# A change to a kernel

A Trainium2 kernel in raw Bass. Each change is traced through the code before it is run; then its result is given, and at the end why.

## The inputs

From the reference program:

~~~python
kernel_name = 'mk_macaron_d1_jaxref_r8_658e68'
_drawn_inputs = setup_inputs
def setup_inputs(seed: int=0):
    np.random.seed(seed)
    _w = jnp.asarray
    def _L0_attn_setup():
        import jax, jax.numpy as jnp
        import numpy as np
        D_MODEL = 128
        N_HEADS = 16
        HEAD_DIM = D_MODEL // N_HEADS
        SCALE = HEAD_DIM ** (-0.5)
        def apply_rotary(x):
            seq_len = x.shape[-2]
            freqs = 10000.0 ** (jnp.arange(0, HEAD_DIM, 2.0, dtype=jnp.float32) / HEAD_DIM)
            t = jnp.arange(seq_len, dtype=jnp.float32)
            angles = t[:, None] * freqs[None, :]
            sin = jnp.sin(angles)[None, None]
            cos = jnp.cos(angles)[None, None]
            x1, x2 = (x[..., ::2], x[..., 1::2])
            return jnp.concatenate([x1 * cos - x2 * sin, x2 * cos + x1 * sin], axis=-1)
        key = jax.random.key(seed)
        ks = jax.random.split(key, 5)
        B, T = (2, 256)
        std = D_MODEL ** (-0.5)
        return {'x': jax.random.normal(ks[0], (B, T, D_MODEL), dtype=jnp.float32), 'qkv_w': jax.random.normal(ks[1], (D_MODEL, 3 * D_MODEL), dtype=jnp.float32) * std, 'qkv_b': jnp.zeros((3 * D_MODEL,), dtype=jnp.float32), 'out_w': jax.random.normal(ks[2], (D_MODEL, D_MODEL), dtype=jnp.float32) * std, 'out_b': jnp.zeros((D_MODEL,), dtype=jnp.float32)}
    _L0_attn_in = _L0_attn_setup()
    def _L0_ffn_setup():
        import jax, jax.numpy as jnp
        import numpy as np
        B, T, C = (4, 256, 128)
        E, F, K = (8, 256, 2)
        key = jax.random.key(seed)
        k0, k1, k2, k3 = jax.random.split(key, 4)
        s = lambda d: 1.0 / np.sqrt(d)
        x = jax.random.normal(k0, (B, T, C), dtype=jnp.float32)
        Wr = jax.random.normal(k1, (E, C), dtype=jnp.float32) * s(C)
        W1 = jax.random.normal(k2, (E, 2 * F, C), dtype=jnp.float32) * s(C)
        W2 = jax.random.normal(k3, (E, C, F), dtype=jnp.float32) * s(F)
        return {'x': x, 'Wr': Wr, 'W1': W1, 'W2': W2}
    _L0_ffn_in = _L0_ffn_setup()
    _d = {'L0_attn_x': _L0_attn_in['x'], 'L0_attn_qkv_w': _L0_attn_in['qkv_w'], 'L0_attn_qkv_b': _L0_attn_in['qkv_b'], 'L0_attn_out_w': _L0_attn_in['out_w'], 'L0_attn_out_b': _L0_attn_in['out_b'], 'L0_ffn_Wr': _L0_ffn_in['Wr'], 'L0_ffn_W1': _L0_ffn_in['W1'], 'L0_ffn_W2': _L0_ffn_in['W2']}
    _x0 = _d['L0_attn_x']
    _d['L0_attn_x'] = jax.random.normal(jax.random.fold_in(jax.random.key(seed), 1), (4, 1024, 128), dtype=_x0.dtype)
    del _x0
    return _d
def setup_inputs(seed=0):
    import zlib
    import numpy as np
    out = dict(_drawn_inputs(seed))
    spreads = {'L0_attn_qkv_b': (0.0, 0.1), 'L0_attn_out_b': (0.0, 0.1)}
    factors = {}
    for name, (base, spread) in spreads.items():
        noise = np.random.default_rng([zlib.crc32(name.encode()), seed]).standard_normal(out[name].shape)
        drawn = base * np.exp(spread * noise) if base else spread * noise
        out[name] = jnp.asarray(drawn.astype(out[name].dtype))
    for name, factor in factors.items():
        out[name] = (out[name] * factor).astype(out[name].dtype)
    return out
~~~

## The kernel

This version passes the check below. Parts that the changes do not touch are left out, as marked.

~~~python
from contextlib import ExitStack
import numpy as np
import concourse.bass as bass
from concourse import mybir
F32 = mybir.dt.float32
BF16 = mybir.dt.bfloat16
F16 = mybir.dt.float16
U32 = mybir.dt.uint32
I32 = mybir.dt.int32
ALU = mybir.AluOpType
ACT = mybir.ActivationFunctionType
AX_X = mybir.AxisListType.X
P = 128
B, T, D = 4, 1024, 128
H, HD = 16, 8
E, F = 8, 256
N = B * T
EPS = 1e-5
# ... lines 19 to 22 left out
SCALE = float(HD) ** -0.5
CH = 512
TPC = CH // P
NCH = N // CH
CPB = T // CH
NH = B * H
KB = T // P
# ... lines 30 to 32 left out
GROUPS = len(K_PARTS)
STACK = GROUPS * HD
STORED = 16 * GROUPS * 2
ROWS = STACK + PARTS
HALF = 64
QUARTERS = 4
QW = T // QUARTERS
VW = 32
PIECE = H * CH // P
QSLOTS = 4
LAG = 2
PSLOTS = 8
HALVES = 2 * KB
MT_AT = 10
OUT_AT = 6
COPY_AT = 3
# ... lines 49 to 58 stand in the diff
def at_least(eng, sem, count):
    if isinstance(count, int) and count <= 0:
        return
    eng.wait_ge(sem, count)
class Banks:
    def __init__(self):
        self.key, self.row, self.out = ([{} for _ in range(QSLOTS)] for _ in range(3))
        self.key_user, self.row_user, self.out_user = ([{} for _ in range(QSLOTS)] for _ in range(3))
        ring, out = list(SCORE_BANKS), OUT_BANK
        user = {}
        for n in range(2 * QSLOTS):
            u = n % QSLOTS
            for i in range(HALVES):
# ... lines 72 to 76 left out
                if i == MT_AT:
                    self.row_user[u] = self.back(user.get(ring[0]), n)
                    self.row[u] = ring[0]
                    user[ring[0]] = ("row", n, 0)
# ... lines 81 to 85 left out
            if u == QSLOTS - 1:
                assert tuple(ring) == SCORE_BANKS and out == OUT_BANK, (ring, out)
# ... lines 88 to 90 left out
BANKS = Banks()
class Order:
    def __init__(self, eng, sem):
        self.eng, self.sem, self.base, self.k = eng, sem, 0, 0
    def start(self, base):
        self.base, self.k = base, 0
    def mark(self, ins):
        self.k += 1
        ins.then_inc(self.sem, 1)
    def wait(self):
        self.eng.wait_ge(self.sem, self.base + self.k)
    def then(self, ins):
        self.mark(ins)
        self.wait()
def steps(eng, count, per, body):
    rounds = count // per
# ... lines 107 to 113 left out
def build(nc, x_in, qkv_w, qkv_b, v_b, out_w, out_b, wr_t, w1_in, w2_t, cos_t, sin_t, out):
    q_stack = nc.dram_tensor("q_stack", (NH, STACK, T), BF16).ap()
    k_stack = nc.dram_tensor("k_stack", (NH, STACK, T), BF16).ap()
    rdens = nc.dram_tensor("rdens", (NCH, 2, H, QW), F32).ap()
    o_parts = nc.dram_tensor("o_parts", (NH, P, QW), F32).ap()
    with ExitStack() as ctx:
        def sb(name, shape, dt=F32):
            return ctx.enter_context(nc.sbuf_tensor(name, shape, dt))
        def sem(name):
            return ctx.enter_context(nc.semaphore(name))
# ... lines 124 to 132 left out
        wqkv = sb("wqkv", [P, 3, D])
        bqk = sb("bqk", [P, 2])
        bv = sb("bv", [P, D])
# ... lines 136 to 141 left out
        blank = sb("blank", [P, CH], BF16)
        expert_id = sb("expert_id", [P, E])
        X = sb("X", [P, N // P, D])
        V = sb("V", [P, B, H, KB, HD])
        stats = sb("stats", [P, 2, TPC, 6])
        mv = sb("mv", [P, 2, TPC, 2])
        var = sb("var", [P, 2, TPC])
        half_var = sb("half_var", [P, 2, TPC])
        rstd = sb("rstd", [P, 2, TPC])
        tmp = sb("tmp", [P, 2, TPC])
# ... lines 152 to 155 left out
        x2n = sb("x2n", [P, TPC, D])
        x2T = sb("x2T", [P, CH])
# ... lines 158 to 172 left out
        raw = rest
        swapped = sb("swapped", [P, 2, CH])
        Q_all = sb("Q", [P, QSLOTS // 2, T], BF16)
        K_all = sb("K", [P, QSLOTS // 2, T], BF16)
        Q = [Q_all[u // 2 * HALF:(u // 2 + 1) * HALF, u % 2, :] for u in range(QSLOTS)]
# ... lines 178 to 181 left out
        vh = sb("vh", [P, 2, KB, VW])
        mx = sb("mx", [P, 2, KB])
        negm = sb("negm", [P, 2, KB])
        mparts = sb("mparts", [P, 2, PARTS, KB], BF16)
        mrow = sb("mrow", [PARTS * KB, 2, P], BF16)
# ... lines 187 to 192 left out
        ps = ctx.enter_context(nc.psum_tensor("ps", [P, 8, 512], F32))
        hid = [ps[:, 0, :], ps[:, 1, :], ps[:, 2, :], ps[:, 3, :]]
        ypsum = [ps[:, 4 + s, :].rearrange("p (t c) -> p t c", t=TPC) for s in range(2)]
        tpsum = ps[:, 6, :]
        qk_bank = [ps[:, 7, :], tpsum]
# ... lines 198 to 211 stand in the diff
        w2_loaded = [sem(f"w2_loaded{e}") for e in range(E)]
        router_loaded = sem("router_loaded")
        w_loaded = sem("w_loaded")
        x_loaded = [sem("x_loaded0"), sem("x_loaded1"), sem("x_loaded_rest")]
# ... lines 216 to 218 left out
        moments_order = sem("moments_order")
# ... lines 220 to 241 left out
        x2n_ready = sem("x2n_ready")
        x2T_in_psum = sem("x2T_in_psum")
        x2T_ready = sem("x2T_ready")
        qk_in_psum = sem("qk_in_psum")
        v_in_psum = sem("v_in_psum")
        v_ready = sem("v_ready")
# ... lines 248 to 253 stand in the diff
        lo_ready = sem("lo_ready")
        stored = [sem("q_stored"), sem("k_stored")]
        head_loaded = [sem(f"head_loaded{u}") for u in range(QSLOTS)]
        max_in_psum = sem("max_in_psum")
        max_read = sem("max_read")
# ... lines 259 to 282 left out
        def _(sp):
            def load_x(c0, c1, done):
                sp.dma_start(X[:, TPC * c0:TPC * c1, :],
# ... lines 286 to 301 left out
            for where, weight in ((wqkv[:], qkv_w), (bqk[:], qkv_b), (bv[:], v_b.to_broadcast((P, D))), (wo[:], out_w),
                                  (bo[:], out_b.to_broadcast((P, D))), (cos[:], cos_t), (sin[:], sin_t)):
                sp.dma_start(where, weight).then_inc(w_loaded, 16)
            def store_parts(r, u, only=(0, 1), halves=(0, 1)):
                for w, stack, which in ((0, q_stack, Q_PARTS), (1, k_stack, K_PARTS)):
# ... lines 307 to 309 left out
                    for g, i in enumerate(which):
                        for a in halves:
                            row = g * HD + a * HD // 2
                            dst = stack[bass.ds(r * H, H), row:row + HD // 2, u * CH:(u + 1) * CH]
                            sp.dma_start(dst, parts[a * HALF:(a + 1) * HALF, w, i, :]).then_inc(stored[w], 16)
            def load_head(r, u):
                n = QSLOTS * r + u
                at_least(sp, probs_used, KB * (n - QSLOTS + 1))
# ... lines 318 to 350 left out
            def load_den(r, u):
                c = CPB * r + u
                at_least(sp, den_inverted, c)
                for a in range(2):
                    src = o_parts[bass.ds(r * H, H), VW * (2 * u + a) + HD, :].rearrange("h (s q) -> h s q", q=PIECE)
                    sp.dma_start(den[a * HALF:(a + 1) * HALF, :], src).then_inc(den_loaded, 16)
            def load_att(r, u):
# ... lines 358 to 364 left out
                for a in range(2):
                    at = P // QUARTERS * (2 * u + a)
                    sp.dma_start(att[:, u, a * QW:(a + 1) * QW], o_parts[bass.ds(r * H, H), at:at + HD, :]).then_inc(att_loaded[u], 16)
# ... lines 368 to 389 left out
            def store_out(c):
                sp.wait_ge(acc_done, E * (NCH + c + 1))
                row = c * CH
                sp.dma_start(out[bass.ds(row, CH), :].rearrange("(t p) d -> p t d", p=P),
                             X[:, bass.ds(c * TPC, TPC), :]).then_inc(out_stored, 16)
# ... lines 395 to 411 left out
        def _(pool):
# ... lines 413 to 417 left out
            for e in range(E):
                seq.then(nc.gpsimd.memset(expert_id[:, e:e + 1], float(e)))
            nc.gpsimd.tensor_copy(identb[:], ident[:]).then_inc(consts_ready, 1)
            def qk_sum(c, w):
                z = 2 * c + w
                pool.wait_ge(rot_ready, z + 1)
                at_least(pool, mid_ready, z - 1)
                nc.gpsimd.tensor_tensor(qf[:, w, :], rot[:, w, 0, :], rot[:, w, 1, :], ALU.add).then_inc(rot_sum, 1)
            def qk_rest(c, w):
                z = 2 * c + w
                pool.wait_ge(rot_sum, z + 1)
                pool.wait_ge(hi_ready, z + 1)
                nc.gpsimd.tensor_tensor(rest[:, w, :], qf[:, w, :], parts[:, w, 0, :], ALU.subtract).then_inc(rest_ready, 1)
            def qk_lo(c, w):
# ... lines 432 to 434 left out
                nc.gpsimd.tensor_tensor(parts[:, w, 2, :], rest[:, w, :], parts[:, w, 1, :], ALU.subtract).then_inc(lo_ready, 1)
            def split(c):
                for w in range(2):
                    qk_sum(c, w)
                    qk_rest(c, w)
                    qk_lo(c, w)
            for u in range(CPB):
                split(u)
            seq.then(nc.gpsimd.memset(vh[:], 1.0))
            seq.then(nc.gpsimd.memset(K_all[32:HALF, :, :], 1.0))
            nc.gpsimd.memset(K_all[HALF + 32:P, :, :], 1.0).then_inc(stacks_ready, 1)
            pool.wait_ge(stacks_ready, 1)
            with pool.Fori(1, NCH // CPB - 1) as r:
                for u in range(CPB):
                    split(CPB * r + u)
# ... lines 450 to 452 left out
            def max_parts(r, u):
# ... lines 454 to 456 left out
                pool.wait_ge(max_read, KB * (n + 1))
                at_least(pool, mT_in_psum, n - 1)
                alone(pool)
                seq.then(nc.gpsimd.tensor_scalar(negm[:, 0, :], mx[:, s, :], -1.0, None, ALU.mult))
                alone(pool)
                seq.then(nc.gpsimd.tensor_copy(mparts[:, s, 0, :], negm[:, 0, :]))
                seq.then(nc.gpsimd.tensor_tensor(negm[:, 1, :], negm[:, 0, :], mparts[:, s, 0, :], ALU.subtract))
                alone(pool)
                seq.then(nc.gpsimd.tensor_copy(mparts[:, s, 1, :], negm[:, 1, :]))
                nc.gpsimd.tensor_tensor(mparts[:, s, 2, :], negm[:, 1, :], mparts[:, s, 1, :], ALU.subtract).then_inc(mparts_ready, 1)
            def v_head(r, u):
                n = QSLOTS * r + u
                at_least(pool, probs_used, KB * (n - 1))
                alone(pool)
                nc.gpsimd.tensor_copy(vh[:, u % 2, :, 0:HD],
                                      V[:].rearrange("p b h k d -> p (b h) k d")[:, bass.ds(n, 1), :, :]
                                      .rearrange("p n k d -> p (n k) d")).then_inc(vh_ready, 1)
            pool.wait_ge(stacks_ready, 1)
            last_chunk = NCH - 1
            def rotate_raw(w):
                at = slice((CPB - 1) * CH, CPB * CH)
                pool.wait_ge(raw_ready, w + 1)
                z = 2 * last_chunk + w
                nc.gpsimd.tensor_tensor(rot[:, w, 0, :], raw[:, w, :], cos[:, at], ALU.mult)
# ... lines 481 to 497 stand in the diff
            for u in range(2, QSLOTS):
                head(0, u)
            with pool.Fori(1, NH // QSLOTS - 1) as r:
                for u in range(QSLOTS):
# ... lines 502 to 505 left out
        def _(sc):
            def xT_copy(p, k, bank=tpsum):
                sc.wait_ge(xT_in_psum, p + 1)
                at_least(sc, logits_in_psum, p - 1)
                nc.scalar.activation(xnT[:, k, :], bank, ACT.Copy).then_inc(xnT_ready, 1)
                at_least(sc, value_in_psum, 2 * E * (p - 1))
                nc.scalar.activation(x_hi[:, k, :], bank, ACT.Copy, scale=X_SCALE).then_inc(x_hi_ready, 1)
            def scale_rows(e):
                sc.wait_ge(w_order, W_DONE[e])
                sc.wait_ge(rows_loaded[e], 16)
                at_least(sc, wT_in_psum, e - 1)
                for k in range(BLK):
                    last = nc.scalar.activation(w1_scaled[:, e % 2, k, :], w1_rows[e][:, k, :], ACT.Copy,
                                                scale=w_scale[:, e, k:k + 1])
                last.then_inc(w_scaled, 1)
            def w_hi_part(e):
                sc.wait_ge(wT_in_psum, e + 1)
                nc.scalar.activation(w1_hi[:, e, :], wpsum[min(e, 1)], ACT.Copy).then_inc(w_hi_ready, 1)
            def x2T_copy(c):
                sc.wait_ge(x2T_in_psum, c + 1)
                at_least(sc, v_in_psum, c)
                nc.scalar.activation(x2T[:], tpsum, ACT.Copy).then_inc(x2T_ready, 1)
            def hi_part(c, w):
                sc.wait_ge(rot_sum, 2 * c + w + 1)
                at_least(sc, stored[w], STORED * c)
                nc.scalar.activation(parts[:, w, 0, :], qf[:, w, :], ACT.Copy).then_inc(hi_ready, 1)
            def mid_part(c, w):
                sc.wait_ge(rest_ready, 2 * c + w + 1)
                nc.scalar.activation(parts[:, w, 1, :], rest[:, w, :], ACT.Copy).then_inc(mid_ready, 1)
            def tanh_of_gap(p):
                sc.wait_ge(gap_ready, p + 1)
                nc.scalar.activation(tanh_gap[:], gap[:], ACT.Tanh, scale=0.5).then_inc(tanh_ready, 1)
            def ffn_chunk(p, k, more, back, weights):
                for e in range(E):
                    for j in range(2):
                        a = 2 * (E * p + e) + j
                        sc.wait_ge(gate_in_psum, a + 1)
                        at_least(sc, act_ready, a - 1)
                        nc.scalar.activation(sg[:, j, :], hid[2 * j], ACT.Silu,
                                             scale=unscale[:, e, 2 + j:3 + j]).then_inc(silu_done, 1)
                        if back is not None and e == 3 and j == 1:
                            x2T_copy(back)
# ... lines 548 to 551 left out
                    if back is not None:
                        if e == 4:
                            hi_part(back, 0)
                        if e == 5:
                            mid_part(back, 0)
                            hi_part(back, 1)
# ... lines 558 to 563 left out
            def ffn(p0, with_qkv):
# ... lines 565 to 568 left out
                with sc.Fori(1, NCH // CPB - 1) as r:
                    for u in range(CPB):
                        chunk(CPB * r + u, u)
# ... lines 572 to 574 left out
            w_hi_part(0)
            xT_copy(0, 0)
            scale_rows(1)
            tanh_of_gap(0)
            ffn(0, True)
# ... lines 580 to 594 stand in the diff
                if not (isinstance(r, int) and r == 0 and u < 2):
                    back = (u - 2) % QSLOTS
                    sc.wait_ge(mrow_loaded[back], 16 * (r + (1 if u >= 2 else 0)))
                nc.scalar.activation(mrow[:, u % 2, :], mpsum[beside], ACT.Copy).then_inc(mrow_ready, 1)
            def o_copy(r, u):
                n = QSLOTS * r + u
                sc.wait_ge(probs_used, KB * (n + 1))
                if not (isinstance(r, int) and r == 0 and u < 2):
                    sc.wait_ge(ot_stored[u % 2], 16 * (2 * r + u // 2))
                nc.scalar.activation(ot[:, u % 2, :], opsum[u], ACT.Copy).then_inc(ot_ready, 1)
            def head(r, u, more=True, first=False):
                n = QSLOTS * r + u
                for i in range(HALVES):
# ... lines 608 to 610 left out
                    sc.wait_ge(scores_in_psum, HALVES * n + i + 1)
                    if j == 0:
                        at_least(sc, probs_used, KB * (n - 1) + kb + 1)
# ... lines 614 to 617 left out
                    if first and i == 3:
                        hi_part(NCH - 1, 1)
                    if first and i == 7:
                        mid_part(NCH - 1, 0)
                    if first and i == HALVES - 1:
# ... lines 623 to 629 stand in the diff
                for u in range(QSLOTS):
                    head(r, u)
            for u in range(QSLOTS):
                head(NH // QSLOTS - 1, u, more=u < QSLOTS - 1)
            tanh_of_gap(NCH)
# ... lines 635 to 637 left out
        def _(pe):
            def transposes(xs, bank=tpsum):
                for t in range(TPC):
                    last = nc.tensor.transpose(bank[:, t * P:(t + 1) * P], xs[:, t, :], ident[:])
                return last
            def x_transposes(p, k, rotated, bank=tpsum):
                pe.wait_ge(xn_ready, p + 1)
                at_least(pe, rot_ready, 2 * rotated)
                at_least(pe, x_lo_ready, p)
                transposes(xn[:, k, :, :], bank).then_inc(xT_in_psum, 1)
# ... lines 648 to 656 left out
            def x2_transposes(c):
                pe.wait_ge(x2n_ready, c + 1)
                at_least(pe, rot_ready, 2 * c)
                transposes(x2n).then_inc(x2T_in_psum, 1)
            def q_or_k(c, w):
                pe.wait_ge(x2T_ready, c + 1)
                if not w:
                    at_least(pe, route_ready, c)
                nc.tensor.matmul(qk_bank[w], wqkv[:, w, :], x2T[:], start=True, stop=True).then_inc(qk_in_psum, 1)
            def values(c, last=False):
                if last:
                    pe.wait_ge(raw_ready, 1)
                else:
                    pe.wait_ge(rot_ready, 2 * c + 1)
                for t in range(TPC):
                    last = nc.tensor.matmul(mpsum_all[:, t * P:(t + 1) * P], x2T[:, t * P:(t + 1) * P], wqkv[:, 2, :],
                                            start=True, stop=True)
                last.then_inc(v_in_psum, 1)
            def router(p, k, valued, bank=rpsum):
                pe.wait_ge(xnT_ready, p + 1)
                at_least(pe, v_ready, valued)
                at_least(pe, gap_ready, p)
                if isinstance(p, int) and p == 1:
                    pe.wait_ge(w_lo_ready, E)
                for t in range(TPC):
                    last = nc.tensor.matmul(bank[:, t, :], xnT[:, k, t * P:(t + 1) * P], wr[:], start=True, stop=True)
                last.then_inc(logits_in_psum, 1)
            def expert_out(m, e):
                pe.wait_ge(act_ready, 2 * m + 2)
                at_least(pe, acc_done, m - 1)
# ... lines 687 to 692 left out
            def out_projection(c, bank=tpsum):
                pe.wait_ge(attn_ready, c + 1)
                for t in range(TPC):
                    last = nc.tensor.matmul(bank[:, t * P:(t + 1) * P], attn[:, t * P:(t + 1) * P], wo[:], start=True, stop=True)
                last.then_inc(proj_in_psum, 1)
            def hidden(bank, e, at, k):
                for n, (w, x) in enumerate(((w1_hi, x_hi), (w1_hi, x_lo), (w1_lo, x_hi))):
                    last = nc.tensor.matmul(bank, w[:, e, at:at + P], x[:, k, :], start=(n == 0), stop=(n == 2))
                return last
            def first_max_scores(t):
                if t < 2:
# ... lines 704 to 712 stand in the diff
                done = 0 if back is None else back + 1
                for e in range(E):
                    m = E * p + e
                    if e == 0:
# ... lines 717 to 719 left out
                    for j in range(2):
                        a = 2 * m + j
                        at_least(pe, silu_done, a - 1)
                        hidden(hid[2 * j], e, F + j * P, k).then_inc(gate_in_psum, 1)
                        at_least(pe, act_ready, a - 1)
# ... lines 725 to 727 left out
                        if back is not None and e == 3 and j == 1:
                            x2_transposes(back)
# ... lines 730 to 737 left out
                    if back is not None:
                        if e == 3:
                            q_or_k(back, 0)
                        if e == 4:
                            q_or_k(back, 1)
                        if e == 5:
                            values(back)
# ... lines 745 to 748 left out
            def ffn(p0, attended):
# ... lines 750 to 761 left out
                with pe.Fori(1, NCH // CPB - 1) as r:
                    for u in range(CPB):
                        chunk(CPB * r + u, u)
# ... lines 765 to 768 left out
                expert_out(E * (p0 + NCH) - 1, E - 1)
            pe.wait_ge(router_loaded, 16)
            pe.wait_ge(consts_ready, 1)
            ffn(0, False)
# ... lines 773 to 791 stand in the diff
                t, half = i // 2, i % 2
                n = QSLOTS * r + u
                if half == 0:
                    pe.wait_ge(max_read, KB * n + t - 1)
                last = nc.tensor.matmul(maxps[t % 2][:, half, :], Q[u][0:STACK, t * P:(t + 1) * P],
                                        K[u][0:STACK, half * CH:(half + 1) * CH], start=True, stop=True)
                if half == 1:
                    last.then_inc(max_in_psum, 1)
            def bank_free(n, last):
                what, dn, i = last
                if what == "key":
                    at_least(pe, probs_ready, HALVES * (n + dn) + i + 1)
                elif what == "row":
                    pe.wait_ge(mrow_ready, n + dn + 2)
                else:
                    at_least(pe, ot_ready, n + dn + 1)
            def max_transpose(r, u, beside, first=False):
                n = QSLOTS * r + u
                pe.wait_ge(mparts_ready, n + 1)
                if not first:
                    bank_free(n - 1, BANKS.row_user[beside])
                nc.tensor.transpose(mpsum[beside], mparts[:, u % 2, :, :].rearrange("p i t -> p (i t)"),
                                    identb[:]).then_inc(mT_in_psum, 1)
            def key_scores(r, u, i, row):
# ... lines 816 to 819 left out
                last = BANKS.key_user[u][i]
                bank_free(n, BANKS.row_user[u] if last == ("row", 0, 0) and not row else last)
                nc.tensor.matmul(score[u][i], K[u][0:ROWS, kb * P:(kb + 1) * P],
                                 Q[u][0:ROWS, j * CH:(j + 1) * CH], start=True, stop=True).then_inc(scores_in_psum, 1)
            def weigh_values(r, u, kb):
                n = QSLOTS * r + u
                if kb == 0:
                    what, dn, i = BANKS.out_user[u]
                    assert (what, dn) == ("key", 0) and i >= 1
                    pe.wait_ge(probs_ready, HALVES * n + i + 1)
                    pe.wait_ge(vh_ready, n + 1)
                else:
                    pe.wait_ge(probs_ready, HALVES * n + 2 * kb + 2)
                for c in range(QUARTERS):
                    last = nc.tensor.matmul(opsum[u][VW * c:VW * (c + 1), :], vh[:, u % 2, kb, :],
# ... lines 835 to 850 stand in the diff
                    kb, j = i // 2, i % 2
                    if i == HALVES - 1 and ahead:
                        operands(r + (u + 3) // QSLOTS, (u + 3) % QSLOTS)
                    if i == MT_AT and row:
                        max_transpose(r + (u + 1) // QSLOTS, (u + 1) % QSLOTS, u)
                    key_scores(r, u, i, row)
# ... lines 857 to 860 left out
                    elif j == 1 and not first:
                        weigh_values(r + (u - 1) // QSLOTS, (u - 1) % QSLOTS, KB + kb - LAG)
                    if early == 0 and i == 5:
                        pe.wait_ge(max_read, KB * NH)
# ... lines 865 to 874 left out
            for u in range(QSLOTS):
                head(NH // QSLOTS - 1, u, maxes=u < 2, row=u < 3, early=u - 2, ahead=u < 1)
            for kb in range(KB - LAG, KB):
# ... lines 878 to 883 left out
        def _(dve):
            moment, rsqrt = Order(dve, moments_order), Order(dve, rsqrt_order)
            picks, weights = Order(dve, route_order), Order(dve, w_order)
            MOMENT_OPS = 2 * TPC
            RSQRT_OPS = 4 + 3 * NEWTON
# ... lines 889 to 891 left out
            def flat(c, t):
                return X[:, tile_of(c, t), :].rearrange("p a d -> p (a d)")
            def moments(i, c, kind):
                moment.start(i * MOMENT_OPS)
                alone(dve)
                for t in range(TPC):
                    moment.mark(nc.vector.bn_stats(stats[:, kind, t, :], flat(c, t)))
                moment.wait()
                alone(dve)
                for t in range(TPC):
                    moment.mark(nc.vector.bn_aggr(mv[:, kind, t, :], stats[:, kind, t, :]))
                moment.wait()
            def inverse_std(i, first, last):
                rsqrt.start(i * RSQRT_OPS)
                v, h, y, w = (x[:, first:last + 1, :] for x in (var, half_var, rstd, tmp))
                rsqrt.then(nc.vector.tensor_scalar(v, mv[:, first:last + 1, :, 1], EPS, None, ALU.add))
                rsqrt.mark(nc.vector.tensor_scalar(h, v, -0.5, None, ALU.mult))
                rsqrt.then(nc.vector.tensor_scalar(w.bitcast(I32), v.bitcast(I32), 1, None, ALU.arith_shift_right))
                rsqrt.then(nc.vector.tensor_scalar(y.bitcast(I32), w.bitcast(I32), -1.0, float(0x5F3759DF),
                                                   ALU.mult, ALU.add))
                for _ in range(NEWTON):
                    rsqrt.then(nc.vector.tensor_tensor(w, y, y, ALU.mult))
                    rsqrt.then(nc.vector.tensor_tensor(w, w, h, ALU.mult))
                    rsqrt.then(nc.vector.scalar_tensor_tensor(out=y, in0=w, scalar=1.5, in1=y, op0=ALU.add, op1=ALU.mult))
                assert rsqrt.k == RSQRT_OPS, (rsqrt.k, RSQRT_OPS)
# ... lines 917 to 924 left out
            def norm2(c):
                at_least(dve, x2T_in_psum, c)
                norm_apply(c, 1, x2n, x2n_ready)
            def x_lo_part(p, k, bank=tpsum):
                dve.wait_ge(x_hi_ready, p + 1)
                at_least(dve, value_in_psum, 2 * E * (p - 1))
                nc.vector.scalar_tensor_tensor(out=x_lo[:, k, :], in0=bank, scalar=X_SCALE, in1=x_hi[:, k, :],
                                               op0=ALU.mult, op1=ALU.subtract).then_inc(x_lo_ready, 1)
# ... lines 933 to 948 left out
            def w_lo_part(e):
                dve.wait_ge(w_hi_ready, e + 1)
                nc.vector.tensor_tensor(w1_lo[:, e, :], wpsum[min(e, 1)], w1_hi[:, e, :], ALU.subtract).then_inc(w_lo_ready, 1)
            def find_top(p, bank=rpsum):
# ... lines 953 to 959 left out
                nc.vector.tensor_tensor(gap[:], top[:, :, 0], top[:, :, 1], ALU.subtract).then_inc(gap_ready, 1)
# ... lines 961 to 965 left out
            def route(p, k):
# ... lines 967 to 971 left out
                each = (P, 2, TPC, E)
                picks.then(nc.vector.tensor_tensor(pick[:], expert_id[:].unsqueeze(1).unsqueeze(1).to_broadcast(each),
                                                   top_idf[:].unsqueeze(3).to_broadcast(each), ALU.is_equal))
                picks.then(nc.vector.tensor_tensor(pick[:], pick[:], wt[:].unsqueeze(3).to_broadcast(each), ALU.mult))
                assert picks.k == ROUTE_OPS, (picks.k, ROUTE_OPS)
                nc.vector.tensor_tensor(rw[:, k, :, :], pick[:, 0, :, :], pick[:, 1, :, :], ALU.add).then_inc(route_ready, 1)
                dve.wait_ge(route_ready, p + 1)
            def gated(f, e, weights=False):
                for j in range(2):
# ... lines 981 to 984 left out
                    at_least(dve, y_in_psum, m - 1)
                    nc.vector.scalar_tensor_tensor(out=act[:, e % 2, j, :], in0=hid[2 * j + 1],
                                                   scalar=unscale[:, e, j:j + 1], in1=sg[:, j, :],
                                                   op0=ALU.mult, op1=ALU.mult).then_inc(act_ready, 1)
                    if weights and j == 0:
                        w_lo_part(e + 1)
            def accumulate(m, e, c, k):
                dve.wait_ge(y_in_psum, m + 1)
                at_least(dve, acc_done, m)
                for t in range(TPC):
                    xt = X[:, tile_of(c, t), :].rearrange("p a d -> p (a d)")
                    last = nc.vector.scalar_tensor_tensor(out=xt, in0=ypsum[e % 2][:, t, :], scalar=rw[:, k, t, e:e + 1],
                                                          in1=xt, op0=ALU.mult, op1=ALU.add)
                last.then_inc(acc_done, 1)
            def invert_denominator(c):
                dve.wait_ge(den_loaded, 32 * (c + 1))
                at_least(dve, rden_stored, 16 * c)
                alone(dve)
                nc.vector.reciprocal(rden_thin[:], den[:]).then_inc(den_inverted, 1)
            def norm_attention(r, u):
                c = CPB * r + u
                dve.wait_ge(att_loaded[u], 64 * (r + 1))
                at_least(dve, proj_in_psum, c)
                nc.vector.tensor_tensor(attn[:], att[:, u, :], rden[:, u, :], ALU.mult).then_inc(attn_ready, 1)
            def add_attention(c, bank=tpsum):
                dve.wait_ge(proj_in_psum, c + 1)
                xs = X[:, bass.ds(c * TPC, TPC), :].rearrange("p t d -> p (t d)")
                nc.vector.tensor_tensor(xs, bank, xs, ALU.add).then_inc(add_order, 1)
                dve.wait_ge(add_order, c + 1)
            def rotate(c, u, w):
                z = 2 * c + w
                dve.wait_ge(qk_in_psum, z + 1)
                at_least(dve, rot_sum, z - 1)
                at = slice(u * CH, (u + 1) * CH)
                nc.vector.scalar_tensor_tensor(out=rot[:, w, 0, :], in0=qk_bank[w], scalar=bqk[:, w:w + 1],
                                               in1=cos[:, at], op0=ALU.add, op1=ALU.mult)
                for half in range(2):
                    src, dst = slice(half * HALF, (half + 1) * HALF), slice((1 - half) * HALF, (2 - half) * HALF)
                    last = nc.vector.scalar_tensor_tensor(out=rot[dst, w, 1, :], in0=qk_bank[w][src, :],
                                                          scalar=bqk[src, w:w + 1], in1=sin[src, at],
                                                          op0=ALU.add, op1=ALU.mult)
                last.then_inc(rot_ready, 1)
            def keep_values(c, b, u):
                dve.wait_ge(v_in_psum, c + 1)
                v_at = V[:, bass.ds(b, 1), :, u * TPC:(u + 1) * TPC, :].rearrange("p b h t d -> p t (b h) d")
                each = bv[:].rearrange("p (h d) -> p h d", h=H).unsqueeze(1).to_broadcast((P, TPC, H, HD))
                nc.vector.tensor_tensor(v_at, vpsum[:], each, ALU.add).then_inc(v_ready, 1)
            def add_bias(c):
                xs = X[:, bass.ds(c * TPC, TPC), :]
                nc.vector.tensor_tensor(xs, xs, bo[:].unsqueeze(1).to_broadcast((P, TPC, D)), ALU.add).then_inc(bias_added, 1)
            def tile_max(n, u, t, pair):
                dve.wait_ge(max_in_psum, KB * n + t + 1)
# ... lines 1037 to 1043 stand in the diff
                attended = p0 > 0
                back = not attended and not first
                rb, ub = (r, 0) if u else (r - 1, 1)
                for e in range(E):
                    gated(p, e, weights=first and not attended and e < E - 1)
                    if first and not attended and e in (0, 3):
                        row_scales(*W_GROUPS[3 if e == 0 else 4])
                    if back and e == 2:
                        norm2(c - 1)
# ... lines 1053 to 1062 left out
                    if not attended:
# ... lines 1064 to 1069 left out
                        if e == (2 if first else 1):
                            inverse_std(c + 1, 0 if more else 1, 1 if back else 0)
# ... lines 1072 to 1078 left out
                        if e == 5 and back:
                            keep_values(c - 1, rb, ub)
                    if attended and more:
                        if e == 1:
                            norm_attention(r + u, 1 - u)
                            if ahead:
                                invert_denominator(c + 2)
                        if e == 2:
# ... lines 1087 to 1093 stand in the diff
                            if first:
                                dve.wait_ge(x_loaded[2], 16)
                            moments(2 * c + 2, c + 2, 0)
                    if e == 7 and more:
                        find_top(p + 1)
            def ffn(p0):
                rounds = NCH // CPB
# ... lines 1101 to 1104 left out
                with dve.Fori(1, rounds - 1) as r:
                    for u in range(CPB):
# ... lines 1107 to 1116 left out
            inverse_std(0, 0, 0)
# ... lines 1118 to 1120 left out
            x_lo_part(0, 0)
            row_scales(*W_GROUPS[2])
            find_top(0)
            route(0, 0)
            ffn(0)
# ... lines 1126 to 1136 stand in the diff
                for t in range(KB):
                    tile_max(n, u, t, maxps[t % 2])
            for u in range(1, QSLOTS):
                head_max(0, u)
            with dve.Fori(1, NH // QSLOTS - 1) as r:
# ... lines 1142 to 1145 left out
                if u == 1:
                    invert_denominator(0)
            add_bias(last_chunk)
            dve.wait_ge(bias_added, NCH)
# ... lines 1150 to 1156 stand in the diff
            find_top(NCH, early_r)
            route(NCH, 0)
            ffn(NCH)
_IN = ["x_in", "qkv_w", "qkv_b", "v_b", "out_w", "out_b", "wr_t", "w1_in", "w2_t", "cos_t", "sin_t"]
def rotary_tables():
    half = HD // 2
    freq = (np.float32(10000.0) ** (np.arange(0, HD, 2, dtype=np.float32) / np.float32(HD))).astype(np.float32)
    angle = (np.arange(T, dtype=np.float32)[None, :] * freq[:, None]).astype(np.float64)
    c, s = np.cos(angle).astype(np.float32), np.sin(angle).astype(np.float32)
    cos_t = np.tile(c, (2 * H, 1))
    sin_t = np.concatenate([np.tile(s, (H, 1)), np.tile(-s, (H, 1))])
    assert cos_t.shape == (H * 2 * half, T)
    return np.ascontiguousarray(cos_t), np.ascontiguousarray(sin_t)
def kernel(L0_attn_x, L0_attn_qkv_w, L0_attn_qkv_b, L0_attn_out_w, L0_attn_out_b, L0_ffn_Wr, L0_ffn_W1, L0_ffn_W2):
    import concourse.bacc as bacc
    from concourse.bass_utils import run_bass_kernel_spmd
    dims = np.arange(D).reshape(H, HD)
# ... lines 1174 to 1197 left out
    return result.results[0]["out"].reshape(B, T, D)
~~~

## The check

Each version is built for the chip and then run in the instruction-level simulator with its race detector on. The run must end, and the outputs must be finite and agree with the reference within bounds. A version can fail by a data race, a semaphore race, a deadlock, NaN or inf, wrong values, a read of memory that it has not written, or a refusal by the build. The simulator fills memory that was never written with NaN and refuses most reads of bytes that still belong to an earlier tile.

## Change 1, to the kernel above

~~~diff
--- before.py
+++ after.py
@@ -49,10 +49,10 @@
 SCORE_BANKS = (0, 1, 2)
 OUT_BANK = 7
 MAX_BANK = 3
-FIRST_PAIRS = 2
-BLANKS = 20
+FIRST_PAIRS = (0, 2, 0, 2, 4, 0, 4, 0)
+BLANKS = 12
 FEW_BLANKS = 2
-FIRST_MT_AT = 4
+FIRST_MT_AT = 6
 W_GROUPS = ((0, 1), (1, 2), (2, 4), (4, 6), (6, 8))
 W_DONE = [sum(4 + b - a for a, b in W_GROUPS if a <= e) for e in range(E)]
 NEWTON = 3
@@ -198,14 +198,16 @@
         early_t = ps[:, 4, :]
         early_r = ps[:, 5, 0:TPC * E].rearrange("p (t e) -> p t e", t=TPC)
         mpsum_all = ps[:, 7, :]
-        idle_bank = ps[:, 4, :]
-        free_score = ps[:, [s for s in SCORE_BANKS if s != BANKS.row[0]][0], :]
+        last_v = V[:, B - 1, :, (CPB - 1) * TPC:CPB * TPC, :].rearrange("p h t d -> p t h d")
+        last_qk_bank = [ps[:, 7, :], ps[:, 0, :]]
+        blank_bank = ps[:, 2, :]
+        assert BANKS.row[0] == 1
         wpsum = [ps[:, 4, :], mpsum_all]
         rpsum = ps[:, 7, 0:TPC * E].rearrange("p (t e) -> p t e", t=TPC)
         vpsum = ps[:, 7, :].rearrange("p (t h d) -> p t h d", t=TPC, h=H)
         score = [[ps[:, BANKS.key[u][i], :] for i in range(HALVES)] for u in range(QSLOTS)]
         maxps = [ps[:, MAX_BANK + 2 * s:MAX_BANK + 2 * s + 2, :] for s in range(2)]
-        first_maxps = [ps[:, 2 * s:2 * s + 2, :] for s in range(FIRST_PAIRS)]
+        first_maxps = [ps[:, b:b + 2, :] for b in FIRST_PAIRS]
         mpsum = [ps[0:PARTS * KB, BANKS.row[u], 0:P // 2].bitcast(BF16) for u in range(QSLOTS)]
         opsum = [ps[:, BANKS.out[u], 0:QW] for u in range(QSLOTS)]
         rows_loaded = [sem(f"rows_loaded{e}") for e in range(E)]
@@ -248,6 +250,8 @@
         rot_ready = sem("rot_ready")
         rot_sum = sem("rot_sum")
         raw_ready = sem("raw_ready")
+        last_norm_order = sem("last_norm_order")
+        last_v_copied = sem("last_v_copied")
         hi_ready = sem("hi_ready")
         rest_ready = sem("rest_ready")
         mid_ready = sem("mid_ready")
@@ -481,17 +485,40 @@
                 nc.gpsimd.tensor_tensor(rot[:, w, 1, :], swapped[:, w, :], sin[:, at], ALU.mult).then_inc(rot_ready, 1)
                 pool.wait_ge(rot_ready, z + 1)
                 nc.gpsimd.tensor_tensor(qf[:, w, :], rot[:, w, 0, :], rot[:, w, 1, :], ALU.subtract).then_inc(rot_sum, 1)
-            rotate_raw(0)
+            def last_norm():
+                norm = Order(pool, last_norm_order)
+                pool.wait_ge(moments_order, 2 * NCH * 2 * TPC)
+                v, h, y, w = (x[:, 1, :] for x in (var, half_var, rstd, tmp))
+                norm.then(nc.gpsimd.tensor_scalar(v, mv[:, 1, :, 1], EPS, None, ALU.add))
+                norm.mark(nc.gpsimd.tensor_scalar(h, v, -0.5, None, ALU.mult))
+                norm.then(nc.gpsimd.tensor_scalar(y.bitcast(I32), v.bitcast(I32), -0.5, float(0x5F3759DF), ALU.mult, ALU.add))
+                for _ in range(NEWTON):
+                    norm.then(nc.gpsimd.tensor_tensor(w, y, y, ALU.mult))
+                    norm.then(nc.gpsimd.tensor_tensor(w, w, h, ALU.mult))
+                    norm.then(nc.gpsimd.tensor_scalar(w, w, 1.5, None, ALU.add))
+                    norm.then(nc.gpsimd.tensor_tensor(y, w, y, ALU.mult))
+                for t in range(TPC):
+                    last = nc.gpsimd.tensor_scalar(x2n[:, t, :], X[:, last_chunk * TPC + t, :], mv[:, 1, t, 0:1], rstd[:, 1, t:t + 1],
+                                                   ALU.subtract, ALU.mult)
+                last.then_inc(x2n_ready, 1)
+            def last_v_bias():
+                pool.wait_ge(last_v_copied, 1)
+                each = bv[:].rearrange("p (h d) -> p h d", h=H).unsqueeze(1).to_broadcast((P, TPC, H, HD))
+                nc.gpsimd.tensor_tensor(last_v, last_v, each, ALU.add).then_inc(v_ready, 1)
+            last_norm()
             max_parts(0, 0)
-            rotate_raw(1)
-            qk_rest(last_chunk, 0)
-            pool.wait_ge(v_ready, NCH)
+            pool.wait_ge(v_ready, NCH - 1)
             def head(r, u):
                 if not (isinstance(r, int) and r == 0 and u == 0):
                     max_parts(r, u)
                 v_head(r, u)
             head(0, 0)
+            rotate_raw(0)
+            rotate_raw(1)
             head(0, 1)
+            last_v_bias()
+            pool.wait_ge(v_ready, NCH)
+            qk_rest(last_chunk, 0)
             qk_rest(last_chunk, 1)
             qk_lo(last_chunk, 0)
             qk_lo(last_chunk, 1)
@@ -580,15 +607,15 @@
             def qk_copy(w):
                 sc.wait_ge(qk_in_psum, 2 * (NCH - 1) + w + 1)
                 sc.wait_ge(lo_ready, 2 * (NCH - 1))
-                nc.scalar.activation(raw[:, w, :], qk_bank[w], ACT.Identity, bias=bqk[:, w:w + 1])
+                bank = last_qk_bank[w]
+                nc.scalar.activation(raw[:, w, :], bank, ACT.Identity, bias=bqk[:, w:w + 1])
                 for half in range(2):
                     src, dst = slice(half * HALF, (half + 1) * HALF), slice((1 - half) * HALF, (2 - half) * HALF)
-                    last = nc.scalar.activation(swapped[dst, w, :], qk_bank[w][src, :], ACT.Identity, bias=bqk[src, w:w + 1])
+                    last = nc.scalar.activation(swapped[dst, w, :], bank[src, :], ACT.Identity, bias=bqk[src, w:w + 1])
                 last.then_inc(raw_ready, 1)
-            x2T_copy(NCH - 1)
-            qk_copy(0)
-            qk_copy(1)
-            hi_part(NCH - 1, 0)
+            def last_v_copy():
+                sc.wait_ge(v_in_psum, NCH)
+                nc.scalar.activation(last_v, vpsum, ACT.Copy).then_inc(last_v_copied, 1)
             def mrow_copy(r, u, beside):
                 n = QSLOTS * r + u
                 sc.wait_ge(mT_in_psum, n + 1)
@@ -623,7 +650,12 @@
                         mid_part(NCH - 1, 1)
                     if i == 5 and not more:
                         xT_copy(NCH, 0, early_t)
+            x2T_copy(NCH - 1)
+            qk_copy(0)
             mrow_copy(0, 0, 0)
+            qk_copy(1)
+            last_v_copy()
+            hi_part(NCH - 1, 0)
             for u in range(QSLOTS):
                 head(0, u, first=(u == 0))
             with sc.Fori(1, NH // QSLOTS - 1) as r:
@@ -704,9 +736,10 @@
                     pe.wait_ge(silu_done, 2 * E * NCH - 1 + t)
                     pe.wait_ge(act_ready, 2 * E * NCH - 1 + t)
                     pe.wait_ge(head_loaded[0], 32)
-                at_least(pe, max_read, t - FIRST_PAIRS + 1)
+                users = [s for s in range(t) if FIRST_PAIRS[s] == FIRST_PAIRS[t]]
+                at_least(pe, max_read, users[-1] + 1 if users else 0)
                 for j in range(2):
-                    last = nc.tensor.matmul(first_maxps[t % FIRST_PAIRS][:, j, :], Q[0][0:STACK, t * P:(t + 1) * P],
+                    last = nc.tensor.matmul(first_maxps[t][:, j, :], Q[0][0:STACK, t * P:(t + 1) * P],
                                             K[0][0:STACK, j * CH:(j + 1) * CH], start=True, stop=True)
                 last.then_inc(max_in_psum, 1)
             def ffn_chunk(p, k, first, more, back, proj, loads, maxes=False):
@@ -773,19 +806,23 @@
             def blanks(count, bank):
                 for _ in range(count):
                     nc.tensor.matmul(bank, blank[:, 0:P], blank[:], start=True, stop=True)
+            def blanks(count, bank):
+                for _ in range(count):
+                    nc.tensor.matmul(bank, blank[:, 0:P], blank[:], start=True, stop=True)
+            def last_q_or_k(w):
+                pe.wait_ge(x2T_ready, NCH)
+                if w:
+                    pe.wait_ge(max_read, KB)
+                nc.tensor.matmul(last_qk_bank[w], wqkv[:, w, :], x2T[:], start=True, stop=True).then_inc(qk_in_psum, 1)
             for t in range(2, KB):
                 if t == 4:
+                    pe.wait_ge(v_ready, NCH - 1)
+                    blanks(BLANKS, last_qk_bank[0])
                     pe.wait_ge(acc_done, E * NCH)
-                    blanks(BLANKS, idle_bank)
-                    x2_transposes(NCH - 1)
-                if t == 5:
-                    q_or_k(NCH - 1, 0)
-                    q_or_k(NCH - 1, 1)
                 first_max_scores(t)
-                if t >= 4:
-                    blanks(FEW_BLANKS, idle_bank)
-            values(NCH - 1, last=True)
-            blanks(FEW_BLANKS, idle_bank)
+                if t > 4:
+                    blanks(FEW_BLANKS, blank_bank)
+            x2_transposes(NCH - 1)
             def operands(r, u):
                 pe.wait_ge(head_loaded[u], 32 * (r + 1))
             def max_scores(r, u, i):
@@ -835,16 +872,22 @@
                                             probs[:, kb % PSLOTS, c * QW:(c + 1) * QW],
                                             start=(kb == 0), stop=(kb == KB - 1), skip_group_check=True)
                 last.then_inc(probs_used, 1)
-            pe.wait_ge(max_read, KB)
-            pe.wait_ge(raw_ready, 2)
+            pe.wait_ge(max_read, KB - 1)
             pe.wait_ge(head_loaded[1], 32)
             for i in range(HALVES):
+                if i == 2:
+                    last_q_or_k(0)
+                if i == 4:
+                    last_q_or_k(1)
                 if i == FIRST_MT_AT:
                     max_transpose(0, 0, 0, first=True)
+                if i == 10:
+                    values(NCH - 1, last=True)
                 max_scores(0, 1, i)
-                if i % 2:
-                    blanks(FEW_BLANKS, free_score)
-            pe.wait_ge(v_ready, NCH)
+                if i % 2 and i > 5:
+                    blanks(FEW_BLANKS, blank_bank)
+            pe.wait_ge(raw_ready, 2)
+            pe.wait_ge(last_v_copied, 1)
             operands(0, 2)
             def head(r, u, maxes=True, row=True, first=False, early=None, ahead=True):
                 for i in range(HALVES):
@@ -1037,7 +1080,7 @@
                 nc.vector.tensor_reduce(mx[:, u % 2, t:t + 1], pair.rearrange("p a b -> p (a b)"), AX_X,
                                         ALU.max).then_inc(max_read, 1)
             def first_max(t):
-                tile_max(0, 0, t, first_maxps[t % FIRST_PAIRS])
+                tile_max(0, 0, t, first_maxps[t])
             def ffn_chunk(p0, r, u, first=False, more=True, route_now=True, ahead=True, maxes=False):
                 c = CPB * r + u
                 p, k = p0 + c, u
@@ -1087,7 +1130,7 @@
                             add_attention(c + 1)
                             moments(2 * NCH + 1 + c, c + 1, 0)
                         if e == 3:
-                            inverse_std(NCH + 3 + c, 0, 0)
+                            inverse_std(NCH + 2 + c, 0, 0)
                     if e == 6 and more:
                         x_lo_part(p + 1, 1 - k)
                         if not attended and ahead:
@@ -1126,11 +1169,8 @@
             last_chunk = NCH - 1
             dve.wait_ge(acc_done, E * NCH)
             moments(2 * NCH - 1, last_chunk, 1)
-            inverse_std(NCH + 1, 1, 1)
-            norm2(last_chunk)
             for t in range(2, KB):
                 first_max(t)
-            keep_values(last_chunk, B - 1, 1)
             def head_max(r, u):
                 n = QSLOTS * r + u
                 at_least(dve, mparts_ready, n - 1)
@@ -1150,7 +1190,7 @@
             norm_attention(0, 0)
             add_attention(0, early_t)
             moments(2 * NCH, 0, 0)
-            inverse_std(NCH + 2, 0, 0)
+            inverse_std(NCH + 1, 0, 0)
             invert_denominator(1)
             norm1(0, NCH, 0)
             x_lo_part(NCH, 0, early_t)
~~~

### Trace

1. The hunks in order.
 - Constants: `FIRST_PAIRS` becomes a tuple of bank starts, `BLANKS` is 12, `FIRST_MT_AT` is 6.
 - Views: `last_v` (of `V`), and in PSUM `last_qk_bank` (banks 7 and 0), `blank_bank` (bank 2), and `first_maxps` with one entry per t.
 - Two new semaphores, `last_norm_order` and `last_v_copied`.
 - Pool: `last_norm` and `last_v_bias` are new, and `rotate_raw` and `qk_rest` move later.
 - ScalarE: `qk_copy` reads the new banks, `last_v_copy` is new, and the order around `mrow_copy` changes.
 - PE: `first_max_scores` has a new wait. Blanks go to bank 7 and then bank 2. The last chunk's transposes, q, k and v matmuls move later.
 - DVE: `first_max` takes the new view, the last `inverse_std`, `norm2` and `keep_values` are removed, and the `inverse_std` indices drop by one.

2. DVE indices. In the first ffn `inverse_std` uses i = 0, then c+1 up to 8 = NCH. The removed call was 9, so the next is NCH+1 = 9, then NCH+2+c = 10 onwards. The bases i*RSQRT_OPS stay contiguous, so no count is skipped.

3. Pool `last_norm`. It waits for `moments_order` >= 2*8*2*4 = 128. The DVE call `moments(15, 7, 1)` has base 120 and adds 8, giving exactly 128. The mean and variance in `mv[:, 1]` are then written. The later call with index 16 starts at 128 and uses kind 0.
 - `h` is only marked, but the following `then` waits for 3, which covers it before `w * h`.
 - Arithmetic: bits*(-0.5) + 0x5F3759DF is the old shift-and-negate seed. Each round forms (y*y*h + 1.5)*y, as before.
 - All operands are in SBUF, which Pool may read and write.

4. Does Pool overwrite `x2n` or `rstd[:, 1]` while chunk 6 still uses them? DVE reached the 128th increment after chunk 6's rotation, which waits for `qk_in_psum`. That matmul follows `x2T_ready`, hence the end of chunk 6's transposes. DVE's own norm reads came earlier still. The reuse is ordered.

5. Does the later `add_bias(last_chunk)` on DVE overtake Pool's read of X? PE's `x2_transposes(7)` waits for `x2n_ready` >= 8, and the scores for head 1 follow it on PE. DVE must see those before it passes `head_max(0, 1)`, and `add_bias` is later. Closed.

6. Last q, k and v banks.
 - The transposes write bank 6. `x2T_copy` reads it, and `last_q_or_k(0)` at i=2 waits for `x2T_ready` >= 8 before `max_scores` i=3 first touches bank 6.
 - q goes to bank 7, read by `qk_copy(0)`. `values` at i=10 waits for `raw_ready` >= 1 before reusing the bank.
 - k goes to bank 0 after `max_read` >= 8, which covers t=7's read of banks 0 and 1. The mT transpose into bank 1 at i=6 follows that same wait.
 - Bank 0 returns to key scores after `raw_ready` >= 2, and bank 7 is next used after `last_v_copied` >= 1.

7. Can the new order hang? ScalarE does `x2T_copy`, `qk_copy(0)`, `mrow_copy(0,0,0)`, `qk_copy(1)`, `last_v_copy`. PE supplies q at i=2, k at i=4, mT at i=6 and values at i=10, and none of these waits for a ScalarE item behind its own. Pool's `max_parts(0, 0)` needs 8 maxima, which DVE gives. `last_v_bias` needs only `last_v_copied`. No cycle appears in the printed lines.

8. First scores, t by t, with banks and PE waits.
 - t=0: banks 0,1; t=1: banks 2,3.
 - t=2: banks 0,1, users [0], `max_read` >= 1.
 - t=3: banks 2,3, users [1], >= 2.
 - t=4: banks 4,5, no user; the `acc_done` >= 64 wait frees the ypsum banks.
 - t=5: banks 0,1, users [0, 2], >= 3.
 - t=6: banks 4,5, users [4], >= 5.
 - t=7: banks 0,1, users [0, 2, 5], >= 6.
 Each score pair is reused only after its own reader, so the scores themselves are ordered.

9. Blanks at t=4 go to bank 7 after `v_ready` >= 7. DVE's `keep_values(6)` gives that, and it comes after the last `find_top` read of that bank. Closed.

10. Blanks at t=5, 6 and 7: `if t > 4: blanks(FEW_BLANKS, blank_bank)`, with `blank_bank = ps[:, 2, :]`. Who last uses bank 2? t=3's scores, with `ps[:, 2:4, :]`. Their reader is DVE's `first_max(3)`, whose end makes `max_read` 4. Has PE waited for 4 before the t=5 blanks?
 - The t=5 wait is `users[-1] + 1` = 3, which says only that `first_max(2)` has ended.
 - The t=4 wait on `acc_done` is met before DVE starts `first_max(2)` at all.
 - `v_ready` is older still.
 - The blanks carry no wait of their own.
 So at `max_read` = 3 DVE moves to `first_max(3)` and streams 1024 fp32 columns from banks 2 and 3. At 0.96 GHz and one element a cycle that is over 1 µs. PE is released by the same increment, runs two 512-column bf16 matmuls for t=5 (about 0.22 µs each when warm) and then writes bank 2 with two blanks. The write falls around DVE's read of the same bank on all partitions.

11. Does a later wait close this? The first one that reaches 4 is at t=6 (>= 5), after the t=5 blanks. The blanks at t=6 and t=7 are covered, those at t=5 are not. The former code sent its blanks to bank 4, which its score pairs (banks 0 to 3) did not use. The Trainium skill's PSUM page says that a TensorE write and a VectorE read on one bank and quadrant at once is a collision that hardware does not arbitrate, and that semaphores must guard it by bank.

12. Weighing. The norm on Pool, the counts and the moved last-chunk work close. The riskiest new access does not: PE's blank matmul into bank 2 after t=5 against DVE's `tensor_reduce` of t=3's pair. No semaphore orders the pair on any schedule, and typical timing makes them overlap. Corrupted maxima could be mild in value; whatever their size, the race detector should object first. The forecast is a data race with a PSUM bank conflict.

Verdict before the run: it fails with a data race (chance of passing: 4 in 100).

### Result

The version failed with a data race.

~~~text
PsumBankConflict: PSUM bank conflict (core 0): PE WRITE(ps) and the earlier DVE READ(ps) both use PSUM bank 2, partitions 0-31, and nothing orders them: the earlier instruction is DVE instruction #921 and engine PE is only synchronized with DVE instructions through #920.
Prior Instruction I-9735 : DVE TensorReduce wait:S[max_in_psum]>=4 out=[dt.float32@mx_set+3:[[16, 128], [1, 1]]] in=[dt.float32@ps_set+1024:[[4096, 128], [1, 1024]]] op=AluOpType.max axis=AxisListType.X  update:S[max_read]++1
Current Instruction I-4891 :  PE Matmult out=[dt.float32@ps_set+1024:[[4096, 128], [1, 512]]] in=[dt.bfloat16@blank_set:[[512, 128], [1, 512]], dt.bfloat16@blank_set:[[512, 128], [1, 128]]] start_tensor_calc=True stop_tensor_calc=True tile_size=(128, 128) tile_position=(0, 0) 
~~~

## Trying a fix

Step 10 found this fault: `ps_set+1024` is bank 2, the PE Matmult is a blank, and the DVE TensorReduce waiting for `max_in_psum` >= 4 is `first_max(3)`. PE's wait for `max_read` >= 3 reaches DVE #920, not #921. Bank 7 is already released and stays PE's until q.

~~~diff
--- before.py
+++ after.py
@@ -822,5 +822,5 @@
                 first_max_scores(t)
                 if t > 4:
-                    blanks(FEW_BLANKS, blank_bank)
+                    blanks(FEW_BLANKS, last_qk_bank[0])
             x2_transposes(NCH - 1)
             def operands(r, u):
~~~

The blanks after t=5, 6 and 7 now follow the t=4 blanks into bank 7. `v_ready` >= 7 released it, and its next reader, `qk_copy(0)`, waits for q, which PE writes later at i=2. No wait or count changes, so no deadlock is added. The later blanks in bank 2 come after `max_read` >= 8. The remaining risk is a fault hidden behind this one in the moved last-chunk work, whose printed waits appear complete. Chance of passing: 86 in 100.

The patched version passed the check.

The patched version passed, so the simulator met no conflict on bank 7 and no second fault; it was not run on a chip. The patch cures the fault: the filler writes leave the bank that DVE still reads. It adds no wait and gives up only the use of bank 2 for the blanks after t=5, 6 and 7. The blanks beside head 1's scores keep bank 2, and no other place needs mending.

## Why change 1 failed

The rule comes from the Trainium skill's PSUM page and step 11: accesses by two engines to one bank and quadrant must be ordered. Before the change the blanks among the first scores used `idle_bank`, bank 4, while the first score pairs used banks 0 to 3, and that disjointness kept them off the banks that `first_max` reads.

A chip would be harmed if the two overlap: the page says that collisions raise an error and corrupt reads. Overlap is likely, but it is not run.

The trace in hindsight. Steps 8, 10 and 11 decided it and hold: the score waits for t=2 to 7 recount correctly, and nothing covers the t=5 blanks before t=6.

Step 4 rests partly on left-out lines: the call of `rotate` for chunk 6, and the PE chunk calls that set `back` for its q matmul. The patched version adds no wait there and passes, so the simulator accepted that chain as it stands. Step 9 rests partly on left-out call sites too, and the pass with bank 7 agrees with it. Steps 6 and 7 are supported by the same pass, which keeps the moved q, k and v work and completes. Step 12's "could be mild in value" is a guess, not run. The trace named no second fault, and none showed.

To carry over. When filler matmuls move to another PSUM bank, or a rotating bank schedule becomes irregular, find for each filler write the last access of another engine to that bank, and the wait that covers it. A wait for the next score pair's own banks covers the filler's bank only where its count also reaches that access, as at t=6 and t=7 but not at t=5.
